# A change to a kernel

A Trainium2 kernel in raw Bass for eight cores. Each change is traced through the code before it is run; then its result is given, and at the end why.

## The inputs

From the reference program:

~~~python
kernel_name = 'mk_seq_preln_d1_jaxref_1024_4d04ab'
def setup_inputs(seed: int = 0):
    np.random.seed(seed)
    _w = jnp.asarray
    def _L0_attn_setup():
        import jax, jax.numpy as jnp
        import numpy as np
        B, S, D = (2, 2048, 1024)
        H = 16
        DH = D // H
        key = jax.random.key(seed)
        k1, k2, k3, k4 = jax.random.split(key, 4)
        scale = 0.02
        x = jax.random.normal(k1, (B, S, D), dtype=jnp.float32)
        W_query = jax.random.normal(k2, (D, D), dtype=jnp.float32) * scale
        W_key = jax.random.normal(k3, (D, D), dtype=jnp.float32) * scale
        W_value = jax.random.normal(k4, (D, D), dtype=jnp.float32) * scale
        return {'x': x, 'W_query': W_query, 'W_key': W_key, 'W_value': W_value}
    _L0_attn_in = _L0_attn_setup()
    def _L0_ffn_setup():
        import jax, jax.numpy as jnp
        import numpy as np
        B, S, D_MODEL, D_HIDDEN = (4, 2048, 1024, 4096)
        def act_quant(x):
            scale = 127.0 / jnp.clip(jnp.max(jnp.abs(x), axis=-1, keepdims=True), 1e-05)
            return jnp.clip(jnp.round(x * scale), -128, 127) / scale
        def weight_quant(w):
            scale = 1.0 / jnp.clip(jnp.mean(jnp.abs(w)), 1e-05)
            return jnp.clip(jnp.round(w * scale), -1, 1) / scale
        def bit_linear(x, w):
            xq = x + jax.lax.stop_gradient(act_quant(x) - x)
            wq = w + jax.lax.stop_gradient(weight_quant(w) - w)
            return jnp.einsum('bsd,hd->bsh', xq, wq)
        def depthwise_conv1d(x_bcl, w, b):
            y = jax.lax.conv_general_dilated(x_bcl, w, window_strides=(1,), padding=[(1, 1)], dimension_numbers=('NCH', 'OIH', 'NCH'), feature_group_count=x_bcl.shape[1])
            return y + b[None, :, None]
        key = jax.random.key(seed)
        ks = jax.random.split(key, 5)
        lim1 = 1.0 / np.sqrt(D_MODEL)
        lim2 = 1.0 / np.sqrt(D_HIDDEN)
        limc = 1.0 / np.sqrt(3.0)
        return {'x': jax.random.normal(ks[0], (B, S, D_MODEL), dtype=jnp.float32), 'w1': jax.random.uniform(ks[1], (D_HIDDEN, D_MODEL), jnp.float32, -lim1, lim1), 'conv_w': jax.random.uniform(ks[2], (D_HIDDEN, 1, 3), jnp.float32, -limc, limc), 'conv_b': jax.random.uniform(ks[3], (D_HIDDEN,), jnp.float32, -limc, limc), 'w2': jax.random.uniform(ks[4], (D_MODEL, D_HIDDEN), jnp.float32, -lim2, lim2)}
    _L0_ffn_in = _L0_ffn_setup()
    _d = {
        "L0_attn_x": _L0_attn_in["x"],
        "L0_attn_W_query": _L0_attn_in["W_query"],
        "L0_attn_W_key": _L0_attn_in["W_key"],
        "L0_attn_W_value": _L0_attn_in["W_value"],
        "L0_ffn_w1": _L0_ffn_in["w1"],
        "L0_ffn_conv_w": _L0_ffn_in["conv_w"],
        "L0_ffn_conv_b": _L0_ffn_in["conv_b"],
        "L0_ffn_w2": _L0_ffn_in["w2"],
    }
    _x0 = _d["L0_attn_x"]
    _d["L0_attn_x"] = jax.random.normal(jax.random.fold_in(jax.random.key(seed), 1), (8, 2048, 1024), dtype=_x0.dtype)
    del _x0
    return _d
~~~

## The kernel

This version passes the check below. Parts that the changes do not touch are left out, as marked.

~~~python
from contextlib import ExitStack
import numpy as np
import concourse.bass as bass
import concourse.mybir as mybir
from concourse.bass_utils import run_bass_kernel_spmd
F32 = mybir.dt.float32
BF16 = mybir.dt.bfloat16
F16 = mybir.dt.float16
F8 = mybir.dt.float8e4
I16 = mybir.dt.int16
AF = mybir.ActivationFunctionType
ALU = mybir.AluOpType
AX = mybir.AxisListType
S = 2048
D = 1024
H = 16
DH = 64
HID = 4096
NCORES = 8
NT = S // 128
GRP = 256
NGRP = S // GRP
VW = DH + 1
QD = 4 * GRP
HR = 12
NP = 8
RP = 8
PM = 3
def unit(t, kind, kc=None):
    at = {"full": ((0, kc, 512),), "a": ((0, 4 * t, 512),),
          "b": ((0, 4 * t + 1, 384), (384, 4 * t + 3, 128)),
          "c": ((256, 4 * t + 2, 256),)}[kind]
# ... lines 33 to 40 left out
UNITS = [(t, i) + u for t in range(4) for i, u in enumerate(units_of(t))]
UN = len(UNITS)
NU = NP * UN
FIRST = [n for n, (t, i, kind, at) in enumerate(UNITS) if i == 0]
LAST = FIRST[1:] + [UN]
def unit_of(u):
    hp, s = divmod(u, UN)
    return (hp,) + UNITS[s]
def masked_before(u):
    hp, s = divmod(u, UN)
    return 12 * hp + sum(kind != "full" for t, i, kind, at in UNITS[:s])
def value_slot(u):
    hp, t, i, kind, at = unit_of(u)
    return u - i + 5 + i // 2 if i < 4 else u + 3
def units_valued_in(slot):
    return [u for u in range(max(0, slot - 5), min(NU, slot - 2))
            if value_slot(u) == slot]
def build_program():
    nc = bass.Bass("TRN2", target_bir_lowering=False)
    x_h = nc.dram_tensor("x", [S, D], F32, kind="ExternalInput").ap()
    wqk_h = nc.dram_tensor("wqk", [NP, 2, 128, D], F32, kind="ExternalInput").ap()
    wv_h = nc.dram_tensor("wv", [D, D], F32, kind="ExternalInput").ap()
    w1q_h = nc.dram_tensor("w1q", [8, 128, HID], F32, kind="ExternalInput").ap()
    w2p_h = nc.dram_tensor("w2p", [128, 32 * D], F32, kind="ExternalInput").ap()
    convw_h = nc.dram_tensor("convw", [128, 96], F32, kind="ExternalInput").ap()
    convb_h = nc.dram_tensor("convb", [128, 32], F32, kind="ExternalInput").ap()
    idbf_h = nc.dram_tensor("idbf", [128, 128], BF16, kind="ExternalInput").ap()
    idf_h = nc.dram_tensor("idf", [128, 128], F32, kind="ExternalInput").ap()
    mask_h = nc.dram_tensor("mask", [128, 128], BF16, kind="ExternalInput").ap()
    negm_h = nc.dram_tensor("negm", [128, 128], BF16, kind="ExternalInput").ap()
    part32_h = nc.dram_tensor("part32", [128, 128], BF16, kind="ExternalInput").ap()
    onesf_h = nc.dram_tensor("onesf", [128, 128], F32, kind="ExternalInput").ap()
    out_h = nc.dram_tensor("out", [S, D], F32, kind="ExternalOutput").ap()
    x1scr = nc.dram_tensor("x1scr", [S, D], F32, kind="Internal").ap()
    t1scr = nc.dram_tensor("t1scr", [8, 128, HID], F8, kind="Internal").ap()
    t2scr = nc.dram_tensor("t2scr", [128, 32 * D], F8, kind="Internal").ap()
    es = ExitStack()
    with es:
        def sem(name):
            return es.enter_context(nc.semaphore(name))
        def sb(name, shape, dt, at=es):
            return at.enter_context(nc.sbuf_tensor(name, shape, dt))
        def ps(name, shape, dt, at=es):
            return at.enter_context(nc.psum_tensor(name, shape, dt))
# ... lines 85 to 110 left out
        v_q = sem("v_q")
        a_k = sem("a_k")
        g_sq = sem("g_sq")
        t_nrm = sem("t_nrm")
        v_nrm = sem("v_nrm")
        v_bias = sem("v_bias")
        t_sc = sem("t_sc")
        a_exp = sem("a_exp")
        g_mask = sem("g_mask")
        t_pv = sem("t_pv")
        v_epi = sem("v_epi")
        g_x1 = sem("g_x1")
        v_ws = sem("v_ws")
        v_fin = sem("v_fin")
        t_fin = sem("t_fin")
        g_guard = sem("g_guard")
        v_eps2 = sem("v_eps2")
# ... lines 128 to 151 left out
        a_own = sem("a_own")
# ... lines 153 to 158 left out
        smalls = sb("smalls", [128, 96], F32)
# ... lines 160 to 179 left out
        qn = sb("qn", [128, 8], F32, esA)
        kn = sb("kn", [128, 8], F32, esA)
        kmin = sb("kmin", [128, 8], F32, esA)
        nbias = sb("nbias", [128, 8], F32, esA)
# ... lines 184 to 194 left out
        PT = sb("PT", [128, RP * 1024], BF16, esA2)
# ... lines 196 to 223 left out
        psO = [ps(f"psO{i}", [128, 512], F32, esB) for i in range(2)]
        esB.close()
        block = es.enter_context(nc.Block())
        BEFORE = {7: 0, 9: 1, 12: 2, 13: 3, 14: 4, 15: 5}
        HALVES = []
        for hp in range(NP - 1):
            HALVES += [UN * hp + h for h in (0, 5, 9, 9, 14, 14, 14, 18, 18, 24,
                                             24, 27, 27, 32, 32, 32)]
        HALVES += [UN * 7 + h for h in (8, 8, 22, 22)]
        NSTEP = 64
        MAGIC = 12582912.0
        def wbuf_slot(n):
            return wbuf[:, (n % 2) * 2048:(n % 2 + 1) * 2048]
        def wbuf_landed(e, n):
            e.wait_ge(d_wb[n % 2], 16 * (n // 2 + 1))
        def wv_quarter(n):
            return wvst[:, 2 * n * D:2 * (n + 1) * D]
        def t8s_slot(i):
            return t8s[:, (i % 2) * 2048:(i % 2 + 1) * 2048]
        def x1_tile(st):
            return x1[:, D * st:D * (st + 1)]
        def q_chunk(c):
            return (qkE, qkO)[c // 4 % 2][:, 512 * (c % 4):512 * (c % 4 + 1)]
        def k_chunk(c):
            at = S + 512 * (c % 4)
            return (qkE, qkO)[c // 4 % 2][:, at:at + 512]
# ... lines 250 to 274 left out
        SCALED = {2: (0, 1), 3: (2,), 4: (3, 4), 5: (5,), 6: (6,), 7: (7,)}
        ROUNDED = {3: (0, 1), 4: (2,), 5: (3, 4), 6: (5,), 7: (6,)}
        TAKEN = (1, 3)
        MAXED = (1, 2)
        LASTQ = 8 * (NGRP - 1)
        def attention_over(e):
            e.wait_ge(t_pv, NU)
            e.wait_ge(a_exp, NU)
            e.wait_ge(v_ws, NSTEP)
            e.wait_ge(v_fin, 4)
            e.wait_ge(d_wo[0], 16 * 16)
            e.wait_ge(d_wo[1], 16 * 16)
# ... lines 287 to 290 left out
        def _(e):
            def load_x(st):
                e.dma_start(out=x1_tile(st), in_=x_h[128 * st:128 * (st + 1), :]
                            ).then_inc(d_x[st], 16)
# ... lines 295 to 299 left out
                ).then_inc(d_wv[n], 16)
            def load_w(k):
                if k >= 2:
                    e.wait_ge(v_ws, k - 1)
                i = k % 16
                if k // 16 in (1, 3):
                    src = w2p_h[:, 2048 * i:2048 * (i + 1)]
                else:
                    src = w1q_h[i // 2, :, 2048 * (i % 2):2048 * (i % 2 + 1)]
                e.dma_start(out=wbuf_slot(k), in_=src).then_inc(d_wb[k % 2], 16)
            e.dma_start(out=idbf[:], in_=idbf_h[:]).then_inc(d_id, 16)
            load_x(0)
# ... lines 312 to 323 left out
            for st in range(4, NT):
                load_x(st)
            def store_t(i):
                e.wait_ge(v_ws, 33 + i)
                if i < 16:
                    dst = t1scr[i // 2, :, 2048 * (i % 2):2048 * (i % 2 + 1)]
                else:
                    dst = t2scr[:, 2048 * (i - 16):2048 * (i - 15)]
                e.dma_start(out=dst, in_=t8s_slot(i)).then_inc(d_wo[i % 2], 16)
# ... lines 333 to 410 left out
        def _(e):
            def load_wqk(hp, w):
                if 2 * hp + w >= 1:
                    e.wait_ge(g_wqk, 2 * hp + w)
                e.dma_start(out=wqkst[:], in_=wqk_h[hp, w]).then_inc(d_wqk, 16)
            def cast_wqk(hp, w):
                if hp >= 2:
                    e.wait_ge(t_qk, 8 * (hp - 1))
                e.wait_ge(d_wqk, 16 * (2 * hp + w + 1))
                at = ((hp % 2) * 2 + w) * D
                e.tensor_copy(wqkb[:, at:at + 512], wqkst[:, 0:512])
                e.tensor_copy(wqkb[:, at + 512:at + 1024],
                              wqkst[:, 512:1024]).then_inc(g_wqk, 1)
            def square(c, w):
                if c >= 2:
                    e.wait_ge(t_nrm, 2 * (c - 2) + w + 1)
                at = 1024 * w + 512 * (c % 2)
                if w == 0:
                    e.wait_ge(v_q, c + 1)
                    src = q_chunk(c)
                else:
                    e.wait_ge(a_k, c + 1)
                    src = k_chunk(c)
                e.tensor_tensor(sqb[:, at:at + 512], src, src,
                                ALU.mult).then_inc(g_sq, 1)
            def mask_unit(u):
                hp, t, i, kind, at = unit_of(u)
                e.wait_ge(a_exp, u + 1)
                sl = pt_unit(u).rearrange("p (h w) -> p h w", w=512)
                for n, (x0, kc, width) in enumerate(at):
                    part = sl[:, :, x0:x0 + 128]
                    inst = e.tensor_tensor(
                        part, part,
                        maskt[:].unsqueeze(1).to_broadcast([128, 2, 128]),
                        ALU.mult)
                inst.then_inc(g_mask, 1)
# ... lines 447 to 457 left out
            def spill_x1(t):
                e.wait_ge(g_x1, 4 * (NP - 1) + t + 1)
                e.dma_start(
                    out=x1scr[512 * t:512 * (t + 1), :]
                    .rearrange("(m p) d -> p m d", p=128),
                    in_=x1[:, 4 * t * D:(4 * t + 4) * D].rearrange(
                        "p (m d) -> p m d", d=D)).then_inc(d_x1s[t], 16)
            def round_first(st):
                e.wait_ge(v_lnc, 1)
                e.wait_ge(g_x1, 4 * (NP - 1) + 1)
                e.wait_ge(t_sc, UN * (NP - 1))
                e.wait_ge(t_nrm, 8 * NP)
                if st >= 1:
                    e.wait_ge(g_xqs, st)
                e.tensor_scalar(xqf[:, (st % 2) * D:(st % 2 + 1) * D],
                                x1_tile(st), lcol(0, 8, 3)[:, st:st + 1],
                                lcol(0, 9, 3)[:, st:st + 1],
                                ALU.mult, ALU.add).then_inc(g_xqf, 1)
            def place_xqs(st):
                i = 0 if st < 3 else (st - 1) // 2
                j = st if st < 3 else (st - 1) % 2
                if st < 3:
                    e.wait_ge(g_xqf, st + 1)
                else:
                    e.wait_ge(a_xqf, st - 2)
                if st >= 2:
                    e.wait_ge(t_xqtr, st - 1)
                e.tensor_scalar(xqs[:, (st % 2) * D:(st % 2 + 1) * D],
                                xqf[:, (st % 2) * D:(st % 2 + 1) * D],
                                lcol(i, 10, 3)[:, j:j + 1],
                                lcol(i, 11, 3)[:, j:j + 1],
                                ALU.mult, ALU.add).then_inc(g_xqs, 1)
            def place_guards():
                e.wait_ge(t_qk, 8 * NP)
                ap = xqT[:].rearrange("p (c s) -> p c s", s=S + 2)
                e.memset(ap[:, :, 0:1], 0.0)
                e.memset(ap[:, :, S + 1:S + 2], 0.0).then_inc(g_guard, 1)
# ... lines 495 to 513 left out
            square(0, 1)
            cast_wqk(1, 0)
            load_wqk(1, 1)
            square(1, 0)
            square(1, 1)
            cast_wqk(1, 1)
            load_wqk(2, 0)
            for c in (2, 3):
                square(c, 0)
                square(c, 1)
            e.wait_ge(d_const, 80)
            for slot in range(NU + 8):
                hp, s = divmod(slot, UN)
                if 1 <= slot <= NU:
                    if unit_of(slot - 1)[3] != "full" and slot <= PM * UN:
                        mask_unit(slot - 1)
                if hp < NP - 1 and s % 9 == 5:
                    square(4 * (hp + 1) + s // 9, 0)
                if hp < NP - 1 and s % 9 == 8:
                    square(4 * (hp + 1) + s // 9, 1)
# ... lines 534 to 542 left out
                            spill_x1(3)
                if hp == NP - 1 and s == 6:
                    place_guards()
                if hp == NP - 1 and s in (21, 22, 24):
                    round_first((21, 22, 24).index(s))
                    place_xqs((21, 22, 24).index(s))
                if hp < NP - 2 and s == 10:
                    cast_wqk(hp + 2, 0)
                    load_wqk(hp + 2, 1)
# ... lines 552 to 588 left out
        def _(e):
# ... lines 590 to 598 left out
            def values(st):
                e.wait_ge(v_lnT, st + 1)
                e.wait_ge(a_wv, 4)
                e.wait_ge(g_wv, 4)
                for nh in range(2):
                    n = 2 * st + nh
                    if n >= 3:
                        m = n - 3
                        if m % 2 == 0:
                            e.wait_ge(v_v, m // 2 + 1)
                        else:
                            e.wait_ge(a_v, m // 2 + 1)
                    for kc in range(8):
                        inst = e.matmul(
                            psV[n % 3][:],
                            ln1T[:, S * kc + 128 * st:S * kc + 128 * (st + 1)],
                            Wvb[:, D * kc + 512 * nh:D * kc + 512 * (nh + 1)],
                            start=(kc == 0), stop=(kc == 7))
                    inst.then_inc(t_v, 1)
            def project(c, w, part, parts, bank):
# ... lines 619 to 636 left out
                if part == parts - 1:
                    inst.then_inc(t_qk, 1)
            def norms(c, w):
                e.wait_ge(g_sq, 2 * c + w + 1)
                if c <= 3 and 2 * c + w >= 1:
                    e.wait_ge(v_nrm, 2 * c + w)
                if c >= 4 and w == 0:
                    e.wait_ge(v_q, c + 1)
                if c >= 4 and w == 1:
                    e.wait_ge(a_k, c + 1)
                if (c, w) in ((15, 0), (23, 0)):
                    e.wait_ge(v_fin, 2 if c == 15 else 4)
                bank = psQK if c >= 4 and w == 0 else psN
                at = 1024 * w + 512 * (c % 2)
                e.matmul(bank[:], part32[:], sqb[:, at:at + 512], start=True,
                         stop=True).then_inc(t_nrm, 1)
            def weight_sum(f):
                e.wait_ge(v_q, 16 if f == 0 else 24)
                e.wait_ge(v_fin, 2 * f + 1)
                e.matmul(psQK[:, 0:1], onesf[:], smalls[:, 30:31],
                         start=True, stop=True).then_inc(t_fin, 1)
            def scores(u):
                hp, t, i, kind, at = unit_of(u)
                qk = (qkE, qkO)[hp % 2]
                if u >= 2:
                    e.wait_ge(a_exp, u - 1)
                bP = psS[u % 2]
                masked = hp >= PM and kind != "full"
# ... lines 665 to 703 left out
            def filler(s):
                if s == 0:
                    e.wait_ge(v_nrm, 8 * NP - 1)
                if s == 9:
                    e.wait_ge(v_nrm, 8 * NP)
                e.matmul((psQK, psN)[s >= 9][:], idbf[:], vaug[:, 0:512],
                         start=True, stop=True, skip_group_check=True)
            def transpose_xq(st):
                e.wait_ge(g_xqs, st + 1)
                if st >= 5:
                    e.wait_ge(a_srow, (st - 3) // 2)
                if st == 0:
                    e.wait_ge(v_nrm, 8 * NP)
                if 1 <= st <= 3:
                    e.wait_ge(v_xqT, st)
                if st >= 4:
                    e.wait_ge(a_xqT, st - 3)
                for c in range(8):
                    at = (st % 2) * D + 128 * c
                    inst = e.transpose(psTb[:, 128 * c:128 * (c + 1)],
                                       xqs[:, at:at + 128], idbf[:])
                inst.then_inc(t_xqtr, 1)
# ... lines 726 to 747 left out
            for slot in range(NU + 6):
# ... lines 749 to 751 left out
                if slot < NU:
                    if s in FIRST:
                        e.wait_ge(v_q, 4 * hp + FIRST.index(s) + 1)
                        e.wait_ge(a_k, 4 * hp + FIRST.index(s) + 1)
                    scores(slot)
                for u in units_valued_in(slot):
                    context(u)
                if slot == 1:
                    norms(3, 0)
                if k == 3 and 3 <= c - 1 < 4 * NP:
                    norms(c - 1, 1)
                if hp < NP - 1:
                    if k < 8:
                        project(c, k // 4, k % 4, 4, (psQK, psN)[k // 4])
                    if (hp, s) in ((2, 33), (4, 33)):
                        weight_sum(hp // 2 - 1)
                    if k == 8:
                        norms(c, 0)
                if hp == NP - 1:
                    filler(s)
                    if s in (25, 28, 31):
                        transpose_xq((s - 25) // 3)
            e.wait_ge(a_exp, NU)
            def first(q):
                e.wait_ge(d_w1[q % 3], 16 * (q // 3 + 1))
                if q % 8 == 0:
                    e.wait_ge(v_xqT, 3)
                    if q >= 8:
                        e.wait_ge(a_xqT, min(2 * (q // 8), NT - 3))
                for j in range(4):
                    n = 4 * q + j
# ... lines 783 to 841 left out
        def _(e):
# ... lines 843 to 866 left out
            def cast_wv(n):
                e.wait_ge(d_wv[n], 16)
                e.activation(out=Wvb[:, 2 * n * D:(2 * n + 1) * D],
                             in_=wvst[:, 2 * n * D:(2 * n + 1) * D],
                             func=AF.Identity).then_inc(a_wv, 1)
            def place_v(st):
                n = 2 * st + 1
                e.wait_ge(t_v, n + 1)
                at = (st * H + 8) * VW
                e.activation(
                    out=vaug[:, at:at + 8 * VW].rearrange(
                        "p (h w) -> p h w", w=VW)[:, :, 0:DH],
                    in_=psV[n % 3][:].rearrange("p (h w) -> p h w", w=DH),
                    func=AF.Identity).then_inc(a_v, 1)
            def rstd2(i):
                nonlocal own
                n = len(batch(i))
                e.wait_ge(v_eps2, i + 1)
                e.activation(out=lcol(i, 5, n), in_=lcol(i, 4, n),
                             func=AF.Ln).then_inc(a_own, 1)
                own += 1
                e.wait_ge(a_own, own)
                e.activation(out=lcol(i, 6, n), in_=lcol(i, 5, n), func=AF.Exp,
                             scale=-0.5).then_inc(a_rstd2, 1)
# ... lines 891 to 899 left out
            def place_xqT(st):
                e.wait_ge(t_xqtr, st + 1)
                e.activation(
                    out=xqT[:].rearrange("p (c s) -> p c s", s=S + 2)[
                        :, :, 1 + 128 * st:1 + 128 * (st + 1)],
                    in_=psTb[:].rearrange("p (c w) -> p c w", w=128),
                    func=AF.Identity).then_inc(a_xqT, 1)
            def place_k(c, bank):
                e.wait_ge(t_qk, 2 * c + 2)
                e.activation(out=k_chunk(c), in_=bank[:],
                             func=AF.Identity).then_inc(a_k, 1)
            def exponent(u):
                hp, t, i, kind, at = unit_of(u)
                it = 4 * hp + t
                if i == 0:
                    e.wait_ge(v_bias, it + 1)
                if u >= RP:
                    e.wait_ge(t_pv, u - RP + 1)
                e.wait_ge(t_sc, u + 1)
                e.activation(
                    out=pt_unit(u).rearrange("p (h w) -> p h w", w=512)[
                        :, :, at[0][0]:512],
                    in_=psS[u % 2][:].rearrange("p (h w) -> p h w", w=512)[
                        :, :, at[0][0]:512],
                    func=AF.Exp, scale=0.125,
                    bias=nbias[:, it % 8:it % 8 + 1]).then_inc(a_exp, 1)
# ... lines 926 to 936 left out
                    norm1(st + 3)
                if st % 4 == 3:
                    place_k(st // 4, psK)
            for slot in range(NU):
                hp, s = divmod(slot, UN)
                exponent(slot)
                if hp < NP - 1 and s % 9 == 7:
                    place_k(4 * (hp + 1) + s // 9, psN)
                if hp == NP - 1:
                    if s == 18:
                        rstd2(0)
                    if s == 32:
                        rstd2(1)
            attention_over(e)
            e.wait_ge(d_conv, 32)
# ... lines 952 to 997 left out
        def _(e):
            own = 0
            def done(inst):
                nonlocal own
                inst.then_inc(v_own, 1)
                own += 1
            def settled():
                e.wait_ge(v_own, own)
# ... lines 1006 to 1027 left out
            def place_v(st):
                n = 2 * st
                e.wait_ge(t_v, n + 1)
                at = st * H * VW
                e.tensor_copy(
                    vaug[:, at:at + 8 * VW].rearrange(
                        "p (h w) -> p h w", w=VW)[:, :, 0:DH],
                    psV[n % 3][:].rearrange("p (h w) -> p h w", w=DH)
                ).then_inc(v_v, 1)
            def place_q(c):
                e.wait_ge(t_qk, 2 * c + 1)
                e.tensor_copy(q_chunk(c), psQK[:]).then_inc(v_q, 1)
            def largest_norm(c, w):
                e.wait_ge(t_nrm, 2 * c + w + 1)
                bank = psQK if c >= 4 and w == 0 else psN
                to = (qn, kn)[w][:, c % 8:c % 8 + 1]
                e.tensor_reduce(to, bank[:], AX.X, ALU.max, negate=True
                                ).then_inc(v_nrm, 1)
            def place_bias(c):
                hp, t = divmod(c, 4)
                at = c % 8
                low = kn[:, at:at + 1]
                e.wait_ge(v_nrm, 2 * c + 2)
                if t >= 1:
                    low = kmin[:, at:at + 1]
                    before = (kn if t == 1 else kmin)[:, at - 1:at]
                    done(e.tensor_tensor(low, kn[:, at:at + 1], before, ALU.min))
                    settled()
                q = qn[:, at:at + 1]
                total, inv, prod, bound = (
                    smalls[:, 16 + n:17 + n] for n in range(4))
                e.tensor_scalar(prod, low, q, 4.0, ALU.mult, ALU.mult)
                done(e.tensor_scalar(total, low, q, -1e-20, ALU.add, ALU.min))
                settled()
                done(e.reciprocal(inv, total))
                settled()
                done(e.scalar_tensor_tensor(bound, prod, inv, total, ALU.mult,
                                            ALU.add))
                settled()
                if hp >= 2:
                    e.wait_ge(a_exp, UN * (hp - 2) + LAST[t])
                e.tensor_scalar_max(nbias[:, at:at + 1], bound, -80.0
                                    ).then_inc(v_bias, 1)
            def normalize_ctx(it):
                hp, t = divmod(it, 4)
                last = UN * hp + LAST[t] - 1
                pv = psPV[:].rearrange("p (h w) -> p h w", w=512)[
                    :, :, 0:4 * VW].rearrange("p h (m v) -> p h m v", v=VW)
                e.wait_ge(t_pv, last + 1)
                if it >= 1:
                    e.wait_ge(v_epi, it)
                done(e.reciprocal(recb[:].rearrange("p (h m) -> p h m", m=4),
                                  pv[:, :, :, DH]))
                settled()
                if it >= 2:
                    e.wait_ge(g_x1, it - 1)
                cx = ctx[:, 512 * (it % 2):512 * (it % 2 + 1)].rearrange(
                    "p (m h d) -> p h m d", h=2, d=DH)
                e.tensor_tensor(
                    cx, pv[:, :, :, 0:DH],
                    recb[:].rearrange("p (h m) -> p h m", m=4).unsqueeze(
                        3).to_broadcast([128, 2, 4, DH]),
                    ALU.mult).then_inc(v_epi, 1)
            def weight_half(k, n):
                wsl = wbuf_slot(k)[:, 1024 * n:1024 * (n + 1)]
                if n == 0:
                    wbuf_landed(e, k)
                if k < 32:
                    at = 32 + 2 * k + n
                    inst = e.tensor_reduce(smalls[:, at:at + 1], wsl, AX.X,
                                           ALU.add, apply_absolute_value=True)
                    if n == 1:
                        inst.then_inc(v_ws, 1)
                    return
                i = k - 32
                scol = 8 if i < 16 else 10
                part = slice(1024 * n, 1024 * (n + 1))
                if n == 0 and i >= 1:
                    e.wait_ge(v_ws, k)
                done(e.tensor_scalar(t1s[:, part], wsl, smalls[:, scol:scol + 1],
                                     -1.0, ALU.mult, ALU.max))
                settled()
                if n == 0 and i >= 2:
                    e.wait_ge(d_wo[i % 2], 16 * (i // 2))
                inst = e.tensor_scalar(t8s_slot(i)[:, part], t1s[:, part], 1.0,
                                       None, ALU.min, saturate=False)
                if n == 1:
                    inst.then_inc(v_ws, 1)
            def sum_columns(f):
                e.wait_ge(v_ws, 16 * (f + 1))
                if f == 1:
                    e.wait_ge(t_fin, 1)
                e.tensor_reduce(smalls[:, 30:31],
                                smalls[:, 32 + 32 * f:64 + 32 * f], AX.X,
                                ALU.add).then_inc(v_fin, 1)
            def mean_weight(f):
                scol = 8 + 2 * f
                e.wait_ge(t_fin, f + 1)
                done(e.tensor_scalar(smalls[:, scol + 1:scol + 2], psQK[:, 0:1],
                                     1.0 / float(D * HID), 1e-5, ALU.mult,
                                     ALU.max))
                settled()
                e.reciprocal(smalls[:, scol:scol + 1],
                             smalls[:, scol + 1:scol + 2]).then_inc(v_fin, 1)
            def place_xqT(st):
                e.wait_ge(t_xqtr, st + 1)
                e.tensor_copy(
                    xqT[:].rearrange("p (c s) -> p c s", s=S + 2)[
                        :, :, 1 + 128 * st:1 + 128 * (st + 1)],
                    psTb[:].rearrange("p (c w) -> p c w", w=128)
                ).then_inc(v_xqT, 1)
            def moments2(i, j):
                xs = tokens(e, batch(i)[j])
                e.bn_stats(bn6b[:, 12 * j:12 * j + 6], xs[:, 0:512])
                done(e.bn_stats(bn6b[:, 12 * j + 6:12 * j + 12], xs[:, 512:1024]))
                settled()
                mv = lnc[:, 48 * (i % 2) + 2 * j:48 * (i % 2) + 2 * j + 2]
                done(e.bn_aggr(mv, bn6b[:, 12 * j:12 * j + 12]))
            def largest(i, j):
                xs = tokens(e, batch(i)[j])
                done(e.tensor_reduce(pcol(i, 2, 3)[:, j:j + 1], xs, AX.X,
                                     ALU.max))
            def smallest(i, j):
                xs = tokens(e, batch(i)[j])
                done(e.tensor_reduce(pcol(i, 3, 3)[:, j:j + 1], xs, AX.X,
                                     ALU.max, negate=True))
# ... lines 1154 to 1161 left out
            def variance(i):
                n = len(batch(i))
                settled()
                e.tensor_scalar_add(lcol(i, 4, n), var_of(i, n),
                                    1e-5).then_inc(v_eps2, 1)
            def factors(i):
                n = len(batch(i))
                settled()
                e.tensor_tensor(pcol(i, 12, n), pcol(i, 2, n), mean_of(i, n),
                                ALU.subtract)
                done(e.tensor_tensor(lcol(i, 13, n), pcol(i, 3, n),
                                     mean_of(i, n), ALU.add))
                settled()
                done(e.tensor_tensor(pcol(i, 7, n), pcol(i, 12, n),
                                     lcol(i, 13, n), ALU.max))
                settled()
                e.wait_ge(a_rstd2, i + 1)
                done(e.tensor_tensor(pcol(i, 14, n), pcol(i, 7, n),
                                     lcol(i, 6, n), ALU.mult))
                settled()
                done(e.tensor_scalar_max(pcol(i, 14, n), pcol(i, 14, n), 1e-5))
                settled()
                e.reciprocal(pcol(i, 12, n), pcol(i, 14, n))
                done(e.tensor_scalar(pcol(i, 15, n), pcol(i, 14, n),
                                     1.0 / 127.0, smalls[:, 9:10], ALU.mult,
                                     ALU.mult))
                settled()
                e.tensor_copy(lcol(i, 10, n), pcol(i, 15, n))
                done(e.scalar_tensor_tensor(lcol(i, 8, n), pcol(i, 12, n), 127.0,
                                            lcol(i, 6, n), ALU.mult, ALU.mult))
                settled()
                e.tensor_scalar_mul(lcol(i, 11, n), pcol(i, 15, n), -1536.0)
                done(e.scalar_tensor_tensor(pcol(i, 13, n), mean_of(i, n), -1.0,
                                            lcol(i, 8, n), ALU.mult, ALU.mult))
                settled()
                e.tensor_scalar_add(lcol(i, 9, n), pcol(i, 13, n),
                                    1536.0).then_inc(v_lnc, 1)
# ... lines 1199 to 1205 left out
            for st in range(NT):
# ... lines 1207 to 1215 left out
                    largest_norm((st - 7) // 4, 0)
                if st in (8, 12):
                    largest_norm((st - 8) // 4, 1)
                    place_bias((st - 8) // 4)
                if st in BEFORE:
                    weight_half(BEFORE[st], 0)
                    weight_half(BEFORE[st], 1)
            for slot in range(NU + 8):
                hp, s = divmod(slot, UN)
                i, k = divmod(s, 9)
                c = 4 * (hp + 1) + i
                if slot == 0:
                    largest_norm(2, 1)
                    place_bias(2)
                if slot == 1:
                    largest_norm(3, 0)
                if s == 3 and hp >= 1:
                    normalize_ctx(4 * hp - 1)
                if k == 3 and 3 <= c - 1 < 4 * NP:
                    largest_norm(c - 1, 1)
                    place_bias(c - 1)
                if hp < NP - 1 and k == 4:
                    place_q(c)
                if s == 7 and hp < NP:
                    normalize_ctx(4 * hp)
                if s == 13:
                    normalize_ctx(4 * hp + 1)
                if s == 24:
                    normalize_ctx(4 * hp + 2)
                if (hp, s) in ((2, 31), (4, 31)):
                    sum_columns(hp // 2 - 1)
                if (hp, s) in ((2, 33), (4, 33)):
                    mean_weight(hp // 2 - 1)
                if hp < NP - 1 and k == 8:
                    largest_norm(c, 0)
                if hp == NP - 1:
                    if s in (9, 12, 15):
                        moments2(0, (s - 9) // 3)
                    if s in (10, 13, 16):
                        largest(0, (s - 10) // 3)
                    if s in (11, 14, 17):
                        smallest(0, (s - 11) // 3)
                    if s == 17:
                        variance(0)
                    if s == 20:
                        factors(0)
                    if s in (25, 28):
                        moments2(1, (s - 25) // 3)
                    if s in (26, 29):
                        largest(1, (s - 26) // 3)
                    if s in (27, 30):
                        smallest(1, (s - 27) // 3)
                    if s == 30:
                        variance(1)
                    if s == 34:
                        factors(1)
                    if s in (26, 29, 32):
                        place_xqT((s - 26) // 3)
                for h in range(HALVES.count(slot)):
                    n = HALVES.index(slot) + h
                    weight_half(6 + n // 2, n % 2)
            attention_over(e)
            e.wait_ge(d_conv, 32)
            def taps(q, js):
# ... lines 1280 to 1405 left out
_PROG_CACHE = {}
# ... lines 1407 to 1458 left out
~~~

## The check

Each version is built for the chip and then run in the instruction-level simulator with its race detector on. The run must end, and the outputs must be finite and agree with the reference within bounds. A version can fail by a data race, a semaphore race, a deadlock, NaN or inf, wrong values, a read of memory that it has not written, or a refusal by the build. The simulator fills memory that was never written with NaN and refuses most reads of bytes that still belong to an earlier tile. The race detector takes semaphore waits and drains, with what follows from them, as order. Queue order serves between TensorE's matmuls and transposes, except in the row-tile case below; on another engine it does not order a compute instruction's write after an earlier compute instruction's read, whatever the distance. It also counts as data races, when nothing orders them, two engines on one PSUM bank and 32-partition quadrant, reads included; two matmuls from different row tiles of one tiling mode into one bank and quadrant; and two Pool instructions in which different Q7 cores both read or both write the same 16 partitions, the cores being counted from each operand's start partition. A wait on an engine's compute instruction covers its earlier compute instructions. Most reads of SBUF or PSUM bytes last written under another tensor's name are refused, padding included.

## Change 1, to the kernel above

~~~diff
--- before.py
+++ after.py
@@ -51,6 +51,8 @@
     return 12 * hp + sum(kind != "full" for t, i, kind, at in UNITS[:s])
 def value_slot(u):
     hp, t, i, kind, at = unit_of(u)
+    if t == 1:
+        return u - i + 6 + i // 2
     return u - i + 5 + i // 2 if i < 4 else u + 3
 def units_valued_in(slot):
     return [u for u in range(max(0, slot - 5), min(NU, slot - 2))
@@ -113,7 +115,6 @@
         g_sq = sem("g_sq")
         t_nrm = sem("t_nrm")
         v_nrm = sem("v_nrm")
-        v_bias = sem("v_bias")
         t_sc = sem("t_sc")
         a_exp = sem("a_exp")
         g_mask = sem("g_mask")
@@ -121,6 +122,11 @@
         v_epi = sem("v_epi")
         g_x1 = sem("g_x1")
         v_ws = sem("v_ws")
+        a_ws = sem("a_ws")
+        g_own = sem("g_own")
+        g_prod = sem("g_prod")
+        a_c = sem("a_c")
+        g_bias = sem("g_bias")
         v_fin = sem("v_fin")
         t_fin = sem("t_fin")
         g_guard = sem("g_guard")
@@ -224,18 +230,25 @@
         psO = [ps(f"psO{i}", [128, 512], F32, esB) for i in range(2)]
         esB.close()
         block = es.enter_context(nc.Block())
-        BEFORE = {7: 0, 9: 1, 12: 2, 13: 3, 14: 4, 15: 5}
+        BEFORE = {7: 1, 9: 3, 12: 6, 13: 8, 14: 10, 15: 12}
+        ASIDE = {6: 0, 8: 2, 10: 4, 11: 5, 12: 7, 13: 9, 14: 11, 15: 13}
+        NASIDE = len(ASIDE)
         HALVES = []
         for hp in range(NP - 1):
-            HALVES += [UN * hp + h for h in (0, 5, 9, 9, 14, 14, 14, 18, 18, 24,
-                                             24, 27, 27, 32, 32, 32)]
-        HALVES += [UN * 7 + h for h in (8, 8, 22, 22)]
+            HALVES += [UN * hp + h for h in (0, 1, 5, 8, 9, 14, 17, 18, 19, 26,
+                                             27, 28, 32, 33)]
+        HALVES += [UN * 7 + h for h in (5, 8)]
         NSTEP = 64
         MAGIC = 12582912.0
         def wbuf_slot(n):
             return wbuf[:, (n % 2) * 2048:(n % 2 + 1) * 2048]
         def wbuf_landed(e, n):
             e.wait_ge(d_wb[n % 2], 16 * (n // 2 + 1))
+        def stepped(e, k):
+            if k in ASIDE.values():
+                e.wait_ge(a_ws, sum(n <= k for n in ASIDE.values()))
+            else:
+                e.wait_ge(v_ws, k + 1 - sum(n < k for n in ASIDE.values()))
         def wv_quarter(n):
             return wvst[:, 2 * n * D:2 * (n + 1) * D]
         def t8s_slot(i):
@@ -280,7 +293,7 @@
         def attention_over(e):
             e.wait_ge(t_pv, NU)
             e.wait_ge(a_exp, NU)
-            e.wait_ge(v_ws, NSTEP)
+            e.wait_ge(v_ws, NSTEP - NASIDE)
             e.wait_ge(v_fin, 4)
             e.wait_ge(d_wo[0], 16 * 16)
             e.wait_ge(d_wo[1], 16 * 16)
@@ -300,7 +313,7 @@
                 ).then_inc(d_wv[n], 16)
             def load_w(k):
                 if k >= 2:
-                    e.wait_ge(v_ws, k - 1)
+                    stepped(e, k - 2)
                 i = k % 16
                 if k // 16 in (1, 3):
                     src = w2p_h[:, 2048 * i:2048 * (i + 1)]
@@ -324,7 +337,7 @@
             for st in range(4, NT):
                 load_x(st)
             def store_t(i):
-                e.wait_ge(v_ws, 33 + i)
+                stepped(e, 32 + i)
                 if i < 16:
                     dst = t1scr[i // 2, :, 2048 * (i % 2):2048 * (i % 2 + 1)]
                 else:
@@ -433,6 +446,31 @@
                     src = k_chunk(c)
                 e.tensor_tensor(sqb[:, at:at + 512], src, src,
                                 ALU.mult).then_inc(g_sq, 1)
+            own = 0
+            def norm_product(c):
+                nonlocal own
+                t = c % 4
+                at = c % 8
+                low = kn[:, at:at + 1]
+                e.wait_ge(v_nrm, 2 * c + 2)
+                if c >= 8:
+                    e.wait_ge(a_c, (c - 8) // 2 + 1)
+                if t >= 1:
+                    low = kmin[:, at:at + 1]
+                    before = (kn if t == 1 else kmin)[:, at - 1:at]
+                    e.tensor_tensor(low, kn[:, at:at + 1], before, ALU.min
+                                    ).then_inc(g_own, 1)
+                    own += 1
+                    e.wait_ge(g_own, own)
+                e.tensor_tensor(smalls[:, 16 + at:17 + at], low,
+                                qn[:, at:at + 1], ALU.mult).then_inc(g_prod, 1)
+            def place_bias(d):
+                e.wait_ge(a_c, d + 1)
+                if d >= 4:
+                    e.wait_ge(a_exp, UN * (d // 2 - 2) + LAST[2 * (d % 2) + 1])
+                at = 2 * (d % 4)
+                e.tensor_scalar(nbias[:, at:at + 2], smalls[:, 26:28], -4.0,
+                                -80.0, ALU.mult, ALU.max).then_inc(g_bias, 1)
             def mask_unit(u):
                 hp, t, i, kind, at = unit_of(u)
                 e.wait_ge(a_exp, u + 1)
@@ -514,6 +552,7 @@
             square(0, 1)
             cast_wqk(1, 0)
             load_wqk(1, 1)
+            norm_product(0)
             square(1, 0)
             square(1, 1)
             cast_wqk(1, 1)
@@ -521,12 +560,23 @@
             for c in (2, 3):
                 square(c, 0)
                 square(c, 1)
+                if c == 2:
+                    norm_product(1)
+            place_bias(0)
             e.wait_ge(d_const, 80)
             for slot in range(NU + 8):
                 hp, s = divmod(slot, UN)
                 if 1 <= slot <= NU:
                     if unit_of(slot - 1)[3] != "full" and slot <= PM * UN:
                         mask_unit(slot - 1)
+                if slot == 2:
+                    norm_product(2)
+                if s % 9 == 3 and 3 <= 4 * (hp + 1) + s // 9 - 1 < 4 * NP:
+                    norm_product(4 * (hp + 1) + s // 9 - 1)
+                if s == 6 and hp < NP:
+                    place_bias(2 * hp + 1)
+                if s == 26 and hp < NP - 1:
+                    place_bias(2 * hp + 2)
                 if hp < NP - 1 and s % 9 == 5:
                     square(4 * (hp + 1) + s // 9, 0)
                 if hp < NP - 1 and s % 9 == 8:
@@ -543,9 +593,9 @@
                             spill_x1(3)
                 if hp == NP - 1 and s == 6:
                     place_guards()
-                if hp == NP - 1 and s in (21, 22, 24):
-                    round_first((21, 22, 24).index(s))
-                    place_xqs((21, 22, 24).index(s))
+                if hp == NP - 1 and s in (25, 26, 28):
+                    round_first((25, 26, 28).index(s))
+                    place_xqs((25, 26, 28).index(s))
                 if hp < NP - 2 and s == 10:
                     cast_wqk(hp + 2, 0)
                     load_wqk(hp + 2, 1)
@@ -644,14 +694,14 @@
                     e.wait_ge(v_q, c + 1)
                 if c >= 4 and w == 1:
                     e.wait_ge(a_k, c + 1)
-                if (c, w) in ((15, 0), (23, 0)):
-                    e.wait_ge(v_fin, 2 if c == 15 else 4)
+                if (c, w) in ((11, 0), (19, 0)):
+                    e.wait_ge(v_fin, 2 if c == 11 else 4)
                 bank = psQK if c >= 4 and w == 0 else psN
                 at = 1024 * w + 512 * (c % 2)
                 e.matmul(bank[:], part32[:], sqb[:, at:at + 512], start=True,
                          stop=True).then_inc(t_nrm, 1)
             def weight_sum(f):
-                e.wait_ge(v_q, 16 if f == 0 else 24)
+                e.wait_ge(v_q, 12 if f == 0 else 20)
                 e.wait_ge(v_fin, 2 * f + 1)
                 e.matmul(psQK[:, 0:1], onesf[:], smalls[:, 30:31],
                          start=True, stop=True).then_inc(t_fin, 1)
@@ -758,19 +808,19 @@
                     context(u)
                 if slot == 1:
                     norms(3, 0)
-                if k == 3 and 3 <= c - 1 < 4 * NP:
+                if k == 2 and 3 <= c - 1 < 4 * NP:
                     norms(c - 1, 1)
                 if hp < NP - 1:
                     if k < 8:
                         project(c, k // 4, k % 4, 4, (psQK, psN)[k // 4])
-                    if (hp, s) in ((2, 33), (4, 33)):
-                        weight_sum(hp // 2 - 1)
-                    if k == 8:
+                    if (hp, s) in ((1, 32), (3, 32)):
+                        weight_sum(hp // 2)
+                    if k == 7:
                         norms(c, 0)
                 if hp == NP - 1:
                     filler(s)
-                    if s in (25, 28, 31):
-                        transpose_xq((s - 25) // 3)
+                    if s in (29, 32, 35):
+                        transpose_xq((s - 29) // 3)
             e.wait_ge(a_exp, NU)
             def first(q):
                 e.wait_ge(d_w1[q % 3], 16 * (q // 3 + 1))
@@ -869,6 +919,26 @@
                 e.activation(out=Wvb[:, 2 * n * D:(2 * n + 1) * D],
                              in_=wvst[:, 2 * n * D:(2 * n + 1) * D],
                              func=AF.Identity).then_inc(a_wv, 1)
+            def weight_sums(k):
+                wbuf_landed(e, k)
+                for n in range(2):
+                    wsl = wbuf_slot(k)[:, 1024 * n:1024 * (n + 1)]
+                    at = 32 + 2 * k + n
+                    inst = e.activation(out=wsl, in_=wsl, func=AF.Abs,
+                                        accum_out=smalls[:, at:at + 1])
+                inst.then_inc(a_ws, 1)
+            def bound_root(d):
+                nonlocal own
+                at = 16 + 2 * (d % 4)
+                e.wait_ge(g_prod, 2 * (d + 1))
+                e.activation(out=smalls[:, 24:26], in_=smalls[:, at:at + 2],
+                             func=AF.Ln).then_inc(a_own, 1)
+                own += 1
+                e.wait_ge(a_own, own)
+                if d >= 1:
+                    e.wait_ge(g_bias, d)
+                e.activation(out=smalls[:, 26:28], in_=smalls[:, 24:26],
+                             func=AF.Exp, scale=0.5).then_inc(a_c, 1)
             def place_v(st):
                 n = 2 * st + 1
                 e.wait_ge(t_v, n + 1)
@@ -912,7 +982,7 @@
                 hp, t, i, kind, at = unit_of(u)
                 it = 4 * hp + t
                 if i == 0:
-                    e.wait_ge(v_bias, it + 1)
+                    e.wait_ge(g_bias, it // 2 + 1)
                 if u >= RP:
                     e.wait_ge(t_pv, u - RP + 1)
                 e.wait_ge(t_sc, u + 1)
@@ -937,15 +1007,23 @@
                     norm1(st + 3)
                 if st % 4 == 3:
                     place_k(st // 4, psK)
+                if st in ASIDE:
+                    weight_sums(ASIDE[st])
+                if st == 15:
+                    bound_root(0)
             for slot in range(NU):
                 hp, s = divmod(slot, UN)
                 exponent(slot)
                 if hp < NP - 1 and s % 9 == 7:
                     place_k(4 * (hp + 1) + s // 9, psN)
+                if s == 4:
+                    bound_root(2 * hp + 1)
+                if s == 24 and hp < NP - 1:
+                    bound_root(2 * hp + 2)
                 if hp == NP - 1:
-                    if s == 18:
+                    if s == 22:
                         rstd2(0)
-                    if s == 32:
+                    if s == 34:
                         rstd2(1)
             attention_over(e)
             e.wait_ge(d_conv, 32)
@@ -1043,31 +1121,6 @@
                 to = (qn, kn)[w][:, c % 8:c % 8 + 1]
                 e.tensor_reduce(to, bank[:], AX.X, ALU.max, negate=True
                                 ).then_inc(v_nrm, 1)
-            def place_bias(c):
-                hp, t = divmod(c, 4)
-                at = c % 8
-                low = kn[:, at:at + 1]
-                e.wait_ge(v_nrm, 2 * c + 2)
-                if t >= 1:
-                    low = kmin[:, at:at + 1]
-                    before = (kn if t == 1 else kmin)[:, at - 1:at]
-                    done(e.tensor_tensor(low, kn[:, at:at + 1], before, ALU.min))
-                    settled()
-                q = qn[:, at:at + 1]
-                total, inv, prod, bound = (
-                    smalls[:, 16 + n:17 + n] for n in range(4))
-                e.tensor_scalar(prod, low, q, 4.0, ALU.mult, ALU.mult)
-                done(e.tensor_scalar(total, low, q, -1e-20, ALU.add, ALU.min))
-                settled()
-                done(e.reciprocal(inv, total))
-                settled()
-                done(e.scalar_tensor_tensor(bound, prod, inv, total, ALU.mult,
-                                            ALU.add))
-                settled()
-                if hp >= 2:
-                    e.wait_ge(a_exp, UN * (hp - 2) + LAST[t])
-                e.tensor_scalar_max(nbias[:, at:at + 1], bound, -80.0
-                                    ).then_inc(v_bias, 1)
             def normalize_ctx(it):
                 hp, t = divmod(it, 4)
                 last = UN * hp + LAST[t] - 1
@@ -1103,7 +1156,7 @@
                 scol = 8 if i < 16 else 10
                 part = slice(1024 * n, 1024 * (n + 1))
                 if n == 0 and i >= 1:
-                    e.wait_ge(v_ws, k)
+                    stepped(e, k - 1)
                 done(e.tensor_scalar(t1s[:, part], wsl, smalls[:, scol:scol + 1],
                                      -1.0, ALU.mult, ALU.max))
                 settled()
@@ -1114,7 +1167,8 @@
                 if n == 1:
                     inst.then_inc(v_ws, 1)
             def sum_columns(f):
-                e.wait_ge(v_ws, 16 * (f + 1))
+                stepped(e, 16 * f + 15)
+                e.wait_ge(a_ws, NASIDE)
                 if f == 1:
                     e.wait_ge(t_fin, 1)
                 e.tensor_reduce(smalls[:, 30:31],
@@ -1216,7 +1270,6 @@
                     largest_norm((st - 7) // 4, 0)
                 if st in (8, 12):
                     largest_norm((st - 8) // 4, 1)
-                    place_bias((st - 8) // 4)
                 if st in BEFORE:
                     weight_half(BEFORE[st], 0)
                     weight_half(BEFORE[st], 1)
@@ -1226,51 +1279,50 @@
                 c = 4 * (hp + 1) + i
                 if slot == 0:
                     largest_norm(2, 1)
-                    place_bias(2)
                 if slot == 1:
                     largest_norm(3, 0)
                 if s == 3 and hp >= 1:
                     normalize_ctx(4 * hp - 1)
-                if k == 3 and 3 <= c - 1 < 4 * NP:
-                    largest_norm(c - 1, 1)
-                    place_bias(c - 1)
-                if hp < NP - 1 and k == 4:
-                    place_q(c)
                 if s == 7 and hp < NP:
                     normalize_ctx(4 * hp)
                 if s == 13:
                     normalize_ctx(4 * hp + 1)
                 if s == 24:
                     normalize_ctx(4 * hp + 2)
-                if (hp, s) in ((2, 31), (4, 31)):
-                    sum_columns(hp // 2 - 1)
-                if (hp, s) in ((2, 33), (4, 33)):
-                    mean_weight(hp // 2 - 1)
-                if hp < NP - 1 and k == 8:
+                if k == 2 and 3 <= c - 1 < 4 * NP:
+                    largest_norm(c - 1, 1)
+                if hp < NP - 1 and k == 4:
+                    place_q(c)
+                if (hp, s) in ((1, 31), (3, 31)):
+                    sum_columns(hp // 2)
+                if (hp, s) in ((1, 33), (3, 33)):
+                    mean_weight(hp // 2)
+                if hp < NP - 1 and k == 7:
                     largest_norm(c, 0)
                 if hp == NP - 1:
-                    if s in (9, 12, 15):
-                        moments2(0, (s - 9) // 3)
-                    if s in (10, 13, 16):
-                        largest(0, (s - 10) // 3)
-                    if s in (11, 14, 17):
-                        smallest(0, (s - 11) // 3)
-                    if s == 17:
+                    if s in (9, 14, 18):
+                        moments2(0, (9, 14, 18).index(s))
+                    if s in (10, 15, 19):
+                        largest(0, (10, 15, 19).index(s))
+                    if s in (11, 17, 21):
+                        smallest(0, (11, 17, 21).index(s))
+                    if s == 21:
                         variance(0)
-                    if s == 20:
+                    if s == 25:
                         factors(0)
-                    if s in (25, 28):
-                        moments2(1, (s - 25) // 3)
-                    if s in (26, 29):
-                        largest(1, (s - 26) // 3)
-                    if s in (27, 30):
-                        smallest(1, (s - 27) // 3)
-                    if s == 30:
+                    if s in (26, 31):
+                        moments2(1, (26, 31).index(s))
+                    if s in (27, 32):
+                        largest(1, (27, 32).index(s))
+                    if s in (28, 33):
+                        smallest(1, (28, 33).index(s))
+                    if s == 33:
                         variance(1)
-                    if s == 34:
-                        factors(1)
-                    if s in (26, 29, 32):
-                        place_xqT((s - 26) // 3)
+                    if s in (30, 33):
+                        place_xqT((s - 30) // 3)
+                if slot == NU:
+                    place_xqT(2)
+                    factors(1)
                 for h in range(HALVES.count(slot)):
                     n = HALVES.index(slot) + h
                     weight_half(6 + n // 2, n % 2)
~~~

### Trace

1. The diff, hunk by hunk.
- `value_slot` gets a branch for t == 1.
- Semaphores: `v_bias` goes; `a_ws`, `g_own`, `g_prod`, `a_c`, `g_bias` come.
- `BEFORE`, the new `ASIDE` and `HALVES` redistribute the 64 weight steps. `stepped` replaces raw `v_ws` waits in `attention_over`, `load_w`, `store_t`, `weight_half` and `sum_columns`.
- Pool gains `norm_product` and `place_bias` (`kn`, `kmin`, `qn`, `smalls` 16 to 23 and 26 to 27, `nbias`) and moves `round_first`.
- TensorE moves `norms`, `weight_sum` and `transpose_xq`.
- ScalarE gains `weight_sums` (`wbuf`, `smalls`) and `bound_root` (`smalls` 16 to 27). Its `exponent` waits on `g_bias`, and `rstd2` moves.
- VectorE loses `place_bias` and reorders its slots. The hunk's closing context keeps `weight_half(6 + n // 2, n % 2)`.

2. `value_slot`: does each unit still get a slot inside the search window? The masked count is 12 per pair, so three per t; full blocks are taken as 4t (`units_of` is left out), giving 3, 7, 11 and 15 units, or UN = 36, in line with slots 0 to 35. The window in `units_valued_in` is `range(max(0, slot - 5), min(NU, slot - 2))`, so u runs from slot-5 to slot-3. For t = 1:
- i = 0 gives u+6.
- i = 1 gives u+5, i = 2 gives u+5, i = 3 gives u+4, i = 4 gives u+4, i = 5 gives u+3, i = 6 gives u+3.

In the old form i = 0 gave u+5, inside the window. Now u = 3 has value slot 9, and at slot 9 the window is 4 to 6. Unit 3 is never returned, so `context(3)` is never called; the same holds for the first unit of t = 1 in each pair.

3. Consequence of step 2. `context` is left out, but the waits `e.wait_ge(t_pv, NU)` and `last + 1` imply one `t_pv` increment per unit. Eight would be missing, so `attention_over` waits for 288 with 280 possible. Sooner, `normalize_ctx(1)` waits `t_pv` for 10 after unit 9, where the t ≤ 1 units supply only 9. This is a hang in its own right, around VectorE slot 13 or soon after. What is first met depends on what happens before that.

4. Weight steps. `BEFORE` covers 1, 3, 6, 8, 10, 12; `ASIDE` covers 0, 2, 4, 5, 7, 9, 11, 13. Together they are 0 to 13, each once. `HALVES` has 14 entries for each of 7 pairs plus 2, or 100 halves, 50 steps. Completing 64 steps needs k = 14 to 63. The increment total 6 + 50 = 56 agrees with `NSTEP - NASIDE`.

Which k does the loop really run? `weight_half(6 + n // 2, n % 2)` starts at 6. In the old code `BEFORE` covered 0 to 5 and 116 halves made 58 steps, 6 to 63, so 6 was right there. Now the loop runs k = 6 to 55: steps 6 to 13 are repeated, 56 to 63 never run.

5. Does a wait protect the repeated k = 6? The first trip is slot 0, n = 0: `weight_half(6, 0)` reads `wbuf_slot(6)`, columns 0 to 2047. `wbuf_landed(e, 6)` waits `d_wb[0]` for 64, met by loads 0, 2, 4, 6.

Slot 0's newest owner is load 14. `load_w(14)` waits `stepped(e, 12)`. Since 12 is not in `ASIDE`, this is `v_ws` ≥ 13 - 7 = 6. VectorE raises `v_ws` to 6 with `weight_half(12, 1)` at st = 15, before the attention loop. So the DMA of load 14 may start there.

6. Is there another order between load 14's write and VectorE's read at slot 0? Load 14 signals only `d_wb[0]`, to 128. VectorE waited for 64 here and for 112 at k = 12; 128 is first asked for by `wbuf_landed(e, 14)`, n = 16. `weight_sums` stops at k = 13, so no ScalarE wait passes that landing on. In the other direction load 14 waits for `v_ws` 6, not for the repeated k = 6, which gives 7.

Step 7 of the loop repeats it: `load_w(15)` waits `a_ws` ≥ 8 for slot 1, and `weight_half(7, 0)` at slot 5 asks `d_wb[1]` only for 64. The sync queue's loop of loads is partly left out, yet no printed wait places load 14 after the read at slot 0. The Trainium skill's DMA page gives the completion semaphore as the ordering a kernel author has, so the read and the DMA write are unordered.

7. Later trips: load 16 waits `stepped(14)`, `v_ws` ≥ 7, reached after the mistaken k = 6. Thus loads keep running ahead of the k being read, and quantized tiles come from wrong data. Stores ask `v_ws` ≥ 25 + i and 56 is eventually reachable, so this bug alone does not hang.

8. `norm_product`, c = 0: waits `v_nrm` 2, then `smalls` 16. For c = 2, `kmin` waits `g_own`. Could `largest_norm(8, w)` overwrite `kn` under Pool's read of c = 0? It waits `t_nrm`, which follows `g_sq` from a Pool `square` queued after that product; a wait on an engine's compute instruction covers its earlier compute instructions, so this closes. Reuse of `smalls[16 + at]` for c ≥ 8 waits `a_c` (c - 8)//2 + 1.

9. `bound_root` and `place_bias`: d = 0 needs `g_prod` 2; Ln is guarded by `a_own` before Exp; d ≥ 1 waits `g_bias` d before rewriting `smalls` 26 to 27. `nbias` reuse at d = 4 waits `a_exp` for LAST[1], after the last reader of that pair of columns. Two negated maxima have a positive product, so Ln is finite unless a norm is zero. Legal operands in SBUF throughout.

10. `weight_sums` writes Abs over its own slot, and `load_w(k + 2)` waits `a_ws` for it. Closed. The last transposes at s = 35 come before `place_xqT(2)` at slot NU, with `t_xqtr` 3 as its wait.

11. Ranking. The read of `wbuf` slot 0 at attention slot 0 against load 14 is unordered on every schedule, and comes ahead of the missing unit 3, which stops `normalize_ctx(1)` later. Wrong values would follow behind both. The forecast is a data race on `wbuf`, with a hang as the runner-up if the unfinished run is reported ahead of the race.

Verdict before the run: it fails with a data race (chance of passing: 2 in 100).

### Result

The version was refused by the build.

~~~text
AssertionError: tensor_tensor on nc.gpsimd: min with in0 dt.float32, in1 dt.float32 and out dt.float32 has no Pool-engine datapath: with a floating-point out the Pool engine runs only pow, or add, subtract and mult on floating-point inputs (neuron-cc: NCC_IBIR766 "the Pool engine only supports pow/add/subtract/mult for float TensorTensor", or NCC_IXCG966 / NCC_IXCG083 when in0 is a 32- or 64-bit integer); use nc.vector.tensor_tensor
  line 1461, in _get_program: _PROG_CACHE[0] = build_program()
  line 423, in build_program: @block.gpsimd
  line 564, in _: norm_product(1)
  line 461, in norm_product: e.tensor_tensor(low, kn[:, at:at + 1], before, ALU.min
~~~

## Trying a fix

The build stops at `norm_product(1)`: `tensor_tensor on nc.gpsimd: min` has fp32 inputs and output, and for such an output Pool runs only pow, add, subtract and mult in a `tensor_tensor`. The change moved this minimum from VectorE to Pool. `norm_product(0)` passed because t = 0 skips it. The repair must keep the running minimum before the product. `before` is a [128, 1] column, so `tensor_scalar` can take it as pointer scalar on Pool, keeping `g_own` and every queue position. The other printed Pool `tensor_tensor` calls multiply. Two traced faults stand behind the refusal and are mended too. Steps 2 and 3: a unit valued at u + 6 needs a window from `slot - 6`. Steps 4 and 5: 14 steps precede the halves, so the 50 looped steps must start at 14.

~~~diff
--- before.py
+++ after.py
@@ -56,5 +56,5 @@
     return u - i + 5 + i // 2 if i < 4 else u + 3
 def units_valued_in(slot):
-    return [u for u in range(max(0, slot - 5), min(NU, slot - 2))
+    return [u for u in range(max(0, slot - 6), min(NU, slot - 2))
             if value_slot(u) == slot]
 def build_program():
@@ -459,6 +459,6 @@
                     low = kmin[:, at:at + 1]
                     before = (kn if t == 1 else kmin)[:, at - 1:at]
-                    e.tensor_tensor(low, kn[:, at:at + 1], before, ALU.min
-                                    ).then_inc(g_own, 1)
+                    e.tensor_scalar(low, kn[:, at:at + 1], before, None,
+                                    ALU.min).then_inc(g_own, 1)
                     own += 1
                     e.wait_ge(g_own, own)
@@ -1326,5 +1326,5 @@
                 for h in range(HALVES.count(slot)):
                     n = HALVES.index(slot) + h
-                    weight_half(6 + n // 2, n % 2)
+                    weight_half(14 + n // 2, n % 2)
             attention_over(e)
             e.wait_ge(d_conv, 32)
~~~

The minimum becomes a tensor-scalar form, the form `place_bias` on Pool already uses with max. The window now returns all 288 units, and the halves run steps 14 to 63 with `v_ws` ending at 56. Steps 15 and 31 precede their column sums. The main risks are a Pool refusal of min in this form too, and waits in left-out lines around `project`, `context` or the loads that do not suit the moved slots. Chance of passing: 77 in 100.

The patched version passed the check.

The pass confirms that the fp32 minimum is accepted on Pool as a `tensor_scalar`, and that the three hunks together satisfy the check; no run tested one alone, and the patched version was not run on a chip. The patch cures the refusal and adds no wait: the minimum stays on Pool, with `g_own` as it was. The window and base hunks mend what steps 2 and 4 found. The patch takes back no part of what the change moved.

## Why change 1 failed

The deciding rule comes from the build's message: it goes by engine, instruction form, opcode and the dtypes of inputs and output together, so no wait or buffer could have saved the line. In the earlier kernel the same minimum stood in `place_bias` on VectorE, as `done(e.tensor_tensor(low, kn[:, at:at + 1], before, ALU.min))`; the engine protected it there.

The trace in hindsight. The forecast of a race was wrong: no program was built. Step 8 visited `norm_product` and checked only waits and column reuse; its line "`kmin` waits `g_own`" passed over the opcode. Step 9 then closed `bound_root` and `place_bias` with "Legal operands in SBUF throughout", and no step asked whether Pool can run a float `ALU.min` in a `tensor_tensor`. The printed warning was the move itself: a VectorE instruction re-emitted on Pool, beside `square`, whose printed Pool `tensor_tensor` uses `ALU.mult`. Two smaller slips did not affect the outcome. Step 1 lists `attention_over` among the places where `stepped` replaces a raw wait, but that wait stays raw, as `e.wait_ge(v_ws, NSTEP - NASIDE)`. Step 5 names columns 0 to 2047, which is the whole slot; `weight_half(6, 0)` reads columns 0 to 1023 of it.

Step 4 holds on the printed lines. So does step 2, apart from the unit counts it takes for the left-out `units_of`, by which it numbers unit 3. No run shows either fault alone; the hang and the race that steps 3, 5 and 6 draw from them rest partly on lines left out. The patched version mends unit 3 (value slot 9, window 4 to 6) by `slot - 6` and the wrong base by `14 + n // 2`. With base 14 the first read of the loop is `weight_half(14, 0)`, which waits for 128 on `d_wb[0]`, load 14's own landing.

To carry over. When a change moves an elementwise instruction from VectorE to Pool, check opcode, instruction form and dtype together against what Pool accepts, before checking waits. Here a float `tensor_tensor` with `ALU.min` was refused while a `tensor_scalar` with the same minimum was built.
